# A change to a kernel

A Trainium2 kernel in Tile for eight cores. Each change is traced through the code before it is run; then its result is given, and at the end why.

## The inputs

From the reference program:

~~~python
kernel_name = 'mk_conv_preact_d1_conv_nchw256_54c41c'
~~~

The reference program's inputs, by name, type and shape, before any split over the cores:

~~~text
x: bfloat16 [64, 256, 28, 28]
L0_conv_M: bfloat16 [256, 256, 3, 3]
L0_conv_Z: bfloat16 [8, 256, 256, 3, 3]
L0_conv_alpha: bfloat16 [256, 1, 1]
L0_conv_rv: bfloat16 [1, 8]
~~~

## The kernel

This version passes the check below.

~~~python
import numpy as np
import concourse.bass as bass
from concourse import mybir
from concourse.libnrt import PhysicalAddress, logical_to_physical_core_id
from concourse.replica_groups import get_dma_mask_from_physical
CORES = ("core_a", "core_b", "hbm")
BF = mybir.dt.bfloat16
F32 = mybir.dt.float32
ALU = mybir.AluOpType
ACT = mybir.ActivationFunctionType
AX = mybir.AxisListType
GROUPS = [list(range(8))]
SLOTS = 6
NI = 8
HW = 784
T = 14
W = 28
def input_shard_spec():
    return {
        "x": (CORES, None, None, None),
        "L0_conv_M": (CORES, None, None, None),
        "L0_conv_Z": (None, CORES, None, None, None),
    }
def _tables():
    p = np.arange(128)
    neg = np.where(p[:, None] // 8 == p[None, :] // 8, -1.0, 0.0).astype(np.float32)
    pick = (p[:96, None] % 32 == np.arange(32)[None, :]).astype(np.float32)
    return neg, pick
def kernel(tc, ins, outs):
    nc = tc.nc
    x, M, Z = ins["x"], ins["L0_conv_M"], ins["L0_conv_Z"]
    alpha, rv = ins["L0_conv_alpha"], ins["L0_conv_rv"]
    out = outs[0]
    neg_np, pick_np = _tables()
    neg_d = nc.inline_tensor(neg_np, name="neg_groups")
    pick_d = nc.inline_tensor(pick_np, name="pick32")
    from contextlib import ExitStack
    with ExitStack() as st:
        const = st.enter_context(tc.sbuf_pool(name="const", bufs=1))
        upool = st.enter_context(tc.sbuf_pool(name="u", bufs=4))
        rpool = st.enter_context(tc.sbuf_pool(name="r", bufs=2))
        tmp = st.enter_context(tc.sbuf_pool(name="tmp", bufs=2))
        opool = st.enter_context(tc.sbuf_pool(name="o", bufs=3))
        psum = st.enter_context(tc.psum_pool(name="ps", bufs=2))
        zt = [upool.tile([96, 2304], BF, name="zt", tag="u") for g in range(3)]
        xt = const.tile([128, NI, 2, HW], BF, name="xt")
        neg = const.tile([128, 128], BF, name="neg")
        pick = const.tile([96, 32], F32, name="pick")
        coef = const.tile([96, 3], BF, name="coef")
        coef32 = const.tile([96, 3], F32, name="coef32")
        rsel = const.tile([96, 3, 32], BF, name="rsel")
        al_b = const.tile([128, 2], BF, name="al_b")
        al = const.tile([128, 2], F32, name="al")
        nc.gpsimd.dma_start(neg[:], neg_d[:])
        nc.scalar.dma_start(pick[:], pick_d[:])
        nc.vector.memset(coef[0:32, 0:1], 1.0)
        for b in range(3):
            for g in range(3):
                v = 3 * g + b
                if v:
                    nc.scalar.dma_start(
                        coef[32 * b:32 * b + 32, g:g + 1],
                        rv[0:1, v - 1:v].to_broadcast([32, 1]),
                    )
        with nc.allow_non_contiguous_dma(reason="two values per partition"):
            nc.scalar.dma_start(al_b[:], alpha.rearrange("(h p) a b -> p (h a b)", p=128))
        for ic in range(2):
            cols = slice(ic * 1152, ic * 1152 + 1152)
            nc.sync.dma_start(zt[0][0:32, cols], M.rearrange("o i a b -> o (i a b)")[:, cols])
            zf = Z.rearrange("k o i a b -> (k o) (i a b)")
            nc.sync.dma_start(zt[0][32:96, cols], zf[0:64, cols])
            nc.sync.dma_start(zt[1][:, cols], zf[64:160, cols])
            nc.sync.dma_start(zt[2][:, cols], zf[160:256, cols])
        for i in range(NI):
            nc.sync.dma_start(
                xt[:, i, :, :], x[i].rearrange("(h p) a b -> p h (a b)", p=128)
            )
        nc.vector.tensor_copy(coef32[:], coef[:])
        nc.vector.tensor_copy(al[:], al_b[:])
        for g in range(3):
            nc.vector.tensor_scalar(rsel[:, g, :], pick[:], coef32[:, g:g + 1], None, op0=ALU.mult)
        gsum = const.tile([128, 2, 96], BF, name="gsum")
        g1 = const.tile([128, 2, 96], BF, name="g1")
        g1h = const.tile([128, 2, 96], BF, name="g1h")
        wmine = const.tile([128, 32, 24], BF, name="wmine")
        wm = wmine[:].rearrange("p j (q c k) -> p q c k j", q=4, c=2)
        wall = const.tile([128, 256, 24], BF, name="wall")
        slots = [const.tile([128, 7, HW], BF, name=f"slot{k}") for k in range(SLOTS)]
        cc = st.enter_context(tc.collective(
            replica_groups=GROUPS, shared_outs=[wall[:]] + [s[:] for s in slots], sems=17 + 16 - SLOTS))
        wps = psum.tile([128, 2, 512], F32, name="wps", tag="A")
        for ic in range(2):
            for tap in range(9):
                for g in range(3):
                    nc.tensor.matmul(
                        wps[:, ic, tap * 32:tap * 32 + 32],
                        zt[g][:, ic * 1152 + tap:(ic + 1) * 1152:9],
                        rsel[:, g, :],
                        start=(g == 0), stop=(g == 2),
                    )
            nc.scalar.activation(wm[:, 0, ic], wps[:, ic, 0:96].rearrange("p (k j) -> p k j", j=32), ACT.Sign)
            nc.scalar.activation(g1[:, ic, :], wps[:, ic, 96:192], ACT.Sign)
            nc.scalar.activation(wm[:, 3, ic], wps[:, ic, 192:288].rearrange("p (k j) -> p k j", j=32), ACT.Sign)
        g3 = lambda t, ic: t[:, ic, :].rearrange("p (k j) -> p k j", j=32)
        nc.vector.tensor_scalar(g1h[:], g1[:], 0.5, None, op0=ALU.mult)
        for ic in range(2):
            nc.vector.tensor_tensor(g3(gsum, ic), wm[:, 0, ic], wm[:, 3, ic], op=ALU.add)
            for q, op in ((1, ALU.add), (2, ALU.subtract)):
                nc.vector.scalar_tensor_tensor(
                    wm[:, q, ic], g3(gsum, ic), 0.5, g3(g1h, ic), op0=ALU.mult, op1=op)
        inc = cc.remote_dma_broadcast_einops(
            wall[:].rearrange("p (r j) c -> p r (j c)", r=8),
            wmine[:].rearrange("p j c -> p (j c)"),
            remote_sem=cc.sems[16], repeat="R p f -> S p R f")
        cc.wait_inc(cc.sems[16], inc, acquire=[wall[:]])
        ut = []
        for i in range(NI):
            mps = psum.tile([128, 2, 112], F32, name="mps", tag="B0")
            for ic in range(2):
                for c in range(7):
                    nc.tensor.matmul(mps[:, ic, :], neg[:], xt[:, i, ic, c * 112:c * 112 + 112],
                                     start=(c == 0), stop=(c == 6))
            nsum = tmp.tile([128, 2], F32, name="nsum")
            nc.vector.tensor_reduce(nsum[:], mps[:], axis=AX.X, op=ALU.add)
            r = rpool.tile([128, 2, HW], BF, name="r")
            for ic in range(2):
                nc.scalar.activation(r[:, ic, :], xt[:, i, ic, :], ACT.Sign,
                                     bias=nsum[:, ic:ic + 1], scale=float(8 * HW))
            u = upool.tile([128, 2, 4, T, W], BF, name="u", tag="u")
            ut.append(u)
            rr = r[:].rearrange("p c (t e w) -> p c t e w", t=T, e=2)
            ev, od = rr[:, :, :, 0, :], rr[:, :, :, 1, :]
            for ic in range(2):
                nc.vector.tensor_tensor(u[:, ic, 1], od[:, ic], ev[:, ic], op=ALU.add)
                nc.vector.tensor_tensor(u[:, ic, 2], od[:, ic], ev[:, ic], op=ALU.subtract)
                nc.vector.tensor_tensor(u[:, ic, 0, 1:T], od[:, ic, 0:T - 1], od[:, ic, 1:T], op=ALU.subtract)
                nc.vector.tensor_scalar(u[:, ic, 0, 0], od[:, ic, 0], -1.0, None, op0=ALU.mult)
                nc.vector.tensor_tensor(u[:, ic, 3, 0:T - 1], ev[:, ic, 1:T], ev[:, ic, 0:T - 1], op=ALU.subtract)
                nc.vector.tensor_scalar(u[:, ic, 3, T - 1], ev[:, ic, T - 1], -1.0, None, op0=ALU.mult)
        spans = {1: (slice(0, W), slice(0, W)), 0: (slice(1, W), slice(0, W - 1)),
                 2: (slice(0, W - 1), slice(1, W))}
        for i in range(NI):
            for oh in range(2):
                ot = opool.tile([128, HW], BF, name="ot")
                pa = psum.tile([128, 2, 512], F32, name="pa", tag="A")
                pb = [psum.tile([128, T, W], F32, name=f"pb{k}", tag=f"B{k}") for k in range(2)]
                dst = {
                    1: pa[:, 0, 0:392].rearrange("p (t w) -> p t w", t=T),
                    2: pa[:, 1, 0:392].rearrange("p (t w) -> p t w", t=T),
                    0: pb[0][:], 3: pb[1][:],
                }
                for pos in (1, 2, 0, 3):
                    n = 0
                    for ic in range(2):
                        for kx in (1, 0, 2):
                            so, si = spans[kx]
                            nc.tensor.matmul(
                                dst[pos][:, :, so],
                                wall[:, 128 * oh:128 * oh + 128, pos * 6 + ic * 3 + kx],
                                ut[i][:, ic, pos, :, si],
                                start=(n == 0), stop=(n == 5),
                            )
                            n += 1
                c12 = tmp.tile([128, 2, 392], F32, name="c12")
                nc.scalar.activation(c12[:], pa[:, :, 0:392], ACT.Copy, scale=al[:, oh:oh + 1])
                sd = tmp.tile([128, 2, 392], F32, name="sd")
                nc.vector.tensor_tensor(sd[:, 0], c12[:, 0], c12[:, 1], op=ALU.add)
                nc.vector.tensor_tensor(sd[:, 1], c12[:, 0], c12[:, 1], op=ALU.subtract)
                t2 = tmp.tile([128, 2, T, W], F32, name="t2")
                xr = xt[:, i, oh, :].rearrange("p (t e w) -> p t e w", t=T, e=2)
                for k in range(2):
                    nc.vector.scalar_tensor_tensor(
                        t2[:, k], pb[k][:], al[:, oh:oh + 1], xr[:, :, k, :],
                        op0=ALU.mult, op1=ALU.add)
                nc.vector.tensor_tensor(
                    ot[:].rearrange("p (t e w) -> p e t w", t=T, e=2),
                    t2[:], sd[:].rearrange("p e (t w) -> p e t w", t=T), op=ALU.add)
                n = 2 * i + oh
                o5 = out.rearrange("(r i) (h p) a b -> i h p r (a b)", r=8, p=128)
                for arm in tc.SwitchCoreId([mybir.EngineType.Pool, mybir.EngineType.SP], n=256):
                    rank = arm.logical % 8
                    root = arm.logical - rank
                    def phys(r):
                        return logical_to_physical_core_id(root + r, arm.node_id_4, trn_type="TRN2")
                    mask = [get_dma_mask_from_physical(phys(r), phys(0)) for r in range(8)]
                    slot = slots[n % SLOTS]
                    if rank:
                        dpa = PhysicalAddress.from_phys(phys(0), node_id=arm.node_id_4)
                        if n >= SLOTS:
                            cc.wait_inc(cc.sems[17 + n - SLOTS], 1, block_collective=True)
                        cc.remote_dma(slot[:, rank - 1], ot[:], remote_sem=cc.sems[n],
                                      pid=dpa.pnc, routing_id=dpa.rid, dma_engine_mask=mask[rank])
                    else:
                        nc.sync.dma_start(o5[i, oh, :, 0], ot[:])
                        cc.wait_inc(cc.sems[n], sum(bin(m).count("1") for m in mask[1:]), acquire=[slot[:]])
                        nc.sync.dma_start(o5[i, oh, :, 1:8], slot[:])
                        if n + SLOTS < 16:
                            for r in range(1, 8):
                                dpa = PhysicalAddress.from_phys(phys(r), node_id=arm.node_id_4)
                                back = get_dma_mask_from_physical(phys(0), phys(r))
                                cc.remote_sem_update(cc.sems[17 + n], pid=dpa.pnc, routing_id=dpa.rid,
                                                     dma_engine_mask=back & -back, release=[slot[:]])
~~~

## The check

Each version is built for the chip and then run in the instruction-level simulator with its race detector on. The run must end, and the outputs must be finite and agree with the reference within bounds. A version can fail by a data race, a semaphore race, a deadlock, NaN or inf, wrong values, a read of memory that it has not written, or a refusal by the build. The simulator fills memory that was never written with NaN and refuses most reads of bytes that still belong to an earlier tile. Tile gives a tile its slot at its first write; tiles of one tag take their slots in the order in which the code first writes them, while other ready work may be reordered; a deadlock over slots is found when the kernel is built.

## Change 1, to the kernel above

~~~diff
--- before.py
+++ after.py
@@ -139,6 +139,7 @@
                 nc.vector.tensor_scalar(u[:, ic, 3, T - 1], ev[:, ic, T - 1], -1.0, None, op0=ALU.mult)
         spans = {1: (slice(0, W), slice(0, W)), 0: (slice(1, W), slice(0, W - 1)),
                  2: (slice(0, W - 1), slice(1, W))}
+        credits = []
         for i in range(NI):
             for oh in range(2):
                 ot = opool.tile([128, HW], BF, name="ot")
@@ -177,6 +178,8 @@
                     t2[:], sd[:].rearrange("p e (t w) -> p e t w", t=T), op=ALU.add)
                 n = 2 * i + oh
                 o5 = out.rearrange("(r i) (h p) a b -> i h p r (a b)", r=8, p=128)
+                if n >= SLOTS:
+                    cc.wait_inc(cc.sems[17 + n - SLOTS], credits[n - SLOTS], block_collective=True)
                 for arm in tc.SwitchCoreId([mybir.EngineType.Pool, mybir.EngineType.SP], n=256):
                     rank = arm.logical % 8
                     root = arm.logical - rank
@@ -186,17 +189,12 @@
                     slot = slots[n % SLOTS]
                     if rank:
                         dpa = PhysicalAddress.from_phys(phys(0), node_id=arm.node_id_4)
-                        if n >= SLOTS:
-                            cc.wait_inc(cc.sems[17 + n - SLOTS], 1, block_collective=True)
                         cc.remote_dma(slot[:, rank - 1], ot[:], remote_sem=cc.sems[n],
                                       pid=dpa.pnc, routing_id=dpa.rid, dma_engine_mask=mask[rank])
                     else:
                         nc.sync.dma_start(o5[i, oh, :, 0], ot[:])
                         cc.wait_inc(cc.sems[n], sum(bin(m).count("1") for m in mask[1:]), acquire=[slot[:]])
                         nc.sync.dma_start(o5[i, oh, :, 1:8], slot[:])
-                        if n + SLOTS < 16:
-                            for r in range(1, 8):
-                                dpa = PhysicalAddress.from_phys(phys(r), node_id=arm.node_id_4)
-                                back = get_dma_mask_from_physical(phys(0), phys(r))
-                                cc.remote_sem_update(cc.sems[17 + n], pid=dpa.pnc, routing_id=dpa.rid,
-                                                     dma_engine_mask=back & -back, release=[slot[:]])
+                if n + SLOTS < 16:
+                    credit = cc.remote_sem_update_broadcast(cc.sems[17 + n], release=[slots[n % SLOTS][:]])
+                    credits.append(credit.ins.remote_sem_inc() * 8)
~~~

### Trace

1. The diff, hunk by hunk.
 - Hunk 1 adds `credits = []`, a Python list filled while the program is built.
 - Hunk 2 adds, before `tc.SwitchCoreId`, a `cc.wait_inc` on `cc.sems[17 + n - SLOTS]` for n >= 6 with amount `credits[n - SLOTS]`. All eight ranks run it.
 - Hunk 3a removes the non-root wait for 1.
 - Hunk 3b removes root's loop of seven `remote_sem_update` calls.
 - Hunk 3c adds, after the switch, `cc.remote_sem_update_broadcast(cc.sems[17 + n], release=[slots[n % SLOTS][:]])` on every rank, and a list entry of `remote_sem_inc() * 8`.
 - No tile, PSUM bank, pool tag or engine operand changes.

2. Hunk 1 and the list index. Does `credits[n - SLOTS]` exist when it is read? The append runs under `if n + SLOTS < 16`, so for n = 0..9, once each and in order. The read runs for n = 6..15 and takes entries 0..9. At n = 6 the list holds entries 0..5 and entry 0 is read. At n = 9 entry 3 is read. At n = 15 it holds ten entries and entry 9 is read. Each entry matches its own n.

3. Semaphore indices. `sems=17 + 16 - SLOTS` gives 27, indices 0..26. Data arrivals use 0..15, the wall broadcast uses 16, and credits use 17..26. The waits use 17 + 0 up to 17 + 9 = 26, the same ten. No index serves two rounds or two purposes.

4. Credit count. Who increments `cc.sems[17 + n]` on one core? Before, only root did, once, through `back & -back`, a mask of one engine, and the wait was for 1. Now each of eight ranks broadcasts once over the group `list(range(8))`. The amount is one broadcast's own increment, taken from `credit.ins.remote_sem_inc()`, times 8. If a broadcast includes its sender, eight equal contributions make exactly the awaited value. The passing kernel's `remote_dma_broadcast_einops` has the form `R p f -> S p R f`, whose eight receivers include the sender, since each core's own part of `wall` is read later. For the semaphore form, the code that decides self-inclusion is left out; the explicit 8 agrees with inclusion.

5. Partial meeting of that wait. Can increments from seven ranks satisfy it while root is missing? The awaited value equals the sum of all eight contributions, and none of the ten semaphores is used twice, so no later round can top it up. The Trainium skill's DMA page warns of two transfers in flight filling one another's count when a wait asks for less than everything; here the wait asks for the whole count. The total therefore includes root's share.

6. Slot reuse, n = 6, slot 0. Root at n = 0 runs `nc.sync.dma_start(o5[i, oh, :, 1:8], slot[:])`, a read of slot 0. A rank r >= 1 writes slot 0 again with `cc.remote_dma(slot[:, rank - 1], ...)` at n = 6. What orders the two? The broadcast at n = 0 carries `release=[slots[0][:]]` and comes after the switch, so on root it is held behind the store's completion. Its increment feeds `cc.sems[17]`, and every rank waits for the full count before the n = 6 switch. The wait keeps `block_collective=True`, so the following remote DMA is held. Middle trip n = 9: slot 3, store of n = 3, semaphore 20. Last trip n = 15: slot 3 again, store of n = 9, semaphore 26. Each is ordered by the same chain.

7. The release on a non-root rank. Does it touch something that never completes? On such a rank the arm runs only the remote DMA out of `ot`; its local slot is never written by a peer. The local release has no outstanding remote arrival to wait for, so its share goes out without waiting on root's store of that round. Root's data wait `cc.sems[n]` still counts only mask bits of ranks 1..7, unchanged.

8. Could the group deadlock? At n = 0..5 there is no credit wait: ranks send, root receives, stores and releases. At n = 6 all wait for the eight credits of n = 0. Root's credit 0 needs arrivals of n = 0, which needed no credit. At n = 12 the wait needs credits of n = 6, whose data needed only credits of n = 0. Dependences always point six rounds back, so the trace order has no cycle.

9. Placement of the wait outside the switch. It has no `acquire` tile, so might it be scheduled before the broadcast that feeds it? Hoisting the n = 6 wait above broadcast 0 on one queue would hang. Between them in program order stand five switches, and a conditional block is scheduled as a discrete unit. The wait also joins the collective sequence by `block_collective=True`. How the builder orders such a wait against earlier broadcasts is not printed; the printed order is sound, and a residual risk stays here.

10. Removed blocks and `ot`. The arm's wait moved ahead of the switch and no other wait went with it. `ot` has three buffers; its readers are still root's local store and the remote DMA, so its rotation keeps the same readers.

11. Leftover increments. Root formerly received no credits; now it receives ten sets. Root also runs the new wait at n = 6..15, covering 17..26, so each increment on every core is consumed by a wait before the end.

12. Weighing. The riskiest access is the remote write into a reused slot at n >= 6. It is closed by root's `release=[slots[n % SLOTS][:]]` together with the full-count wait using `credits[n - SLOTS]`. Second is the meaning of the broadcast's increment and the placement of the free-standing wait, either of which would show as a hang. The printed lines show matching counts and an acyclic order, so the forecast is a pass.

Verdict before the run: it passes the check (chance of passing: 77 in 100).

### Result

The version deadlocked.

~~~text
concourse.bass_interp.DeadlockException: Deadlock detected!
 Core 2 deadlocked waiting for Sem128 (DMAHOSTGEN0_88), sem=64 is_ge 112 in instruction I-40063
 Core 2 deadlocked waiting for Sem118 (collective_17_88), sem=16 is_ge 128 in instruction I-23371
~~~

## Trying a fix

Both lines concern core 2. Its `collective_17` semaphore, `cc.sems[17]`, stands at 16 while the n = 6 wait asks for 128. The amount is `credits[0]`, set by `credit.ins.remote_sem_inc() * 8`, so the call returned 16. A broadcast push adds 2 from each sender to every receiver, 16 from eight ranks; likely the signal broadcast counts alike. Then 16 means that all eight credits arrived, and the returned value is already the group total. The added `* 8` asks for eight times that, so the blocking Pool wait holds the later sends. The DMAHOSTGEN0 wait, 64 against 112, likely is a consequence. The repair must await exactly one total. The list entry feeds all ten waits, so mending it there covers them; `wall` already passes its `inc` unmultiplied.

~~~diff
--- before.py
+++ after.py
@@ -198,3 +198,3 @@
                 if n + SLOTS < 16:
                     credit = cc.remote_sem_update_broadcast(cc.sems[17 + n], release=[slots[n % SLOTS][:]])
-                    credits.append(credit.ins.remote_sem_inc() * 8)
+                    credits.append(credit.ins.remote_sem_inc())
~~~

Each wait now asks for 16, the value core 2 had reached, and that total still includes root's credit, released only after its store has read the slot. Semaphores 17 to 26 each serve one round, so nothing else can fill the count. The remaining risk is that 16 was one sender's share, which would leave the slot rewrite unordered and show as a race, or that the free-standing wait hides a second fault. The exact agreement of 16 makes a pass likely. Chance of passing: 87 in 100.

The patched version passed the check.

The pass confirms that the unmultiplied amount suffices and, with no race reported, that slot reuse stays ordered, though the patched version was not run on a chip. The patch cures the fault and gives up no part of the change. That a signal broadcast counts like a data push was a guess at left-out lines, marked likely; the pass fits it.

## Why change 1 failed

A wait for every sender's share must ask for the total that reaches one receiver, and a push broadcast's returned increment already holds all eight senders' shares; for the credit broadcast this rests on the message and the pass. Before the change root alone sent a credit, through the one-engine mask `back & -back`, and 1 was awaited. A chip would be expected to hang too (not run): the Trainium skill on debugging hangs lists unsatisfiable semaphore waits.

The trace in hindsight. Step 4 went wrong. It took the amount as "one broadcast's own increment" without checking whether the returned figure was one sender's share or the receiver's total, and read the literal 8 as evidence for its own correctness.

The printed kernel has a comparison: `inc = cc.remote_dma_broadcast_einops(...)` is followed by `cc.wait_inc(cc.sems[16], inc, acquire=[wall[:]])`. All eight cores push there and `wall` needs all eight parts, yet `inc` is awaited unmultiplied. Step 4 cited that very broadcast, but only for self-inclusion.

Steps 5, 6 and 11 inherit the error: the awaited count is never reached, so no credit wait is met. Step 8 found no cycle, but tested only who depends on whom; an acyclic order does not help an amount that is too large. Step 9 placed the residual risk in hoisting, which the message does not show and the patched version did not meet, though it left the wait where it stood. Step 12 named the increment's meaning as a possible hang, yet ranked it second. Its statement that the printed lines show matching counts is false, since no printed line says that `remote_sem_inc()` is one sender's share.

To carry over. When a point-to-point credit becomes a broadcast from every core, settle whether the returned increment is per sender or the receiver's total before multiplying by the group size, and compare it with how the kernel already awaits a broadcast's returned count.
